# A change to a kernel

A Trainium2 kernel in raw Bass. Each change is traced through the code before it is run; then its result is given, and at the end why.

## The inputs

From the reference program:

~~~python
kernel_name = 'mk_flamingo_gated_d2_seqx_r8_2c9d9b'
~~~

The reference program's inputs, by name, type and shape:

~~~text
x: float32 [2, 512, 128]
ctx_768: float32 [2, 32, 96]
g_xattn: float32 [2]
g_ffn: float32 [2]
L0_xattn_ln1_g: float32 [128]
L0_xattn_ln1_b: float32 [128]
L0_xattn_ln2_g: float32 [96]
L0_xattn_ln2_b: float32 [96]
L0_xattn_Wq: float32 [128, 128]
L0_xattn_bq: float32 [128]
L0_xattn_Wk: float32 [96, 128]
L0_xattn_bk: float32 [128]
L0_xattn_Wv: float32 [96, 128]
L0_xattn_bv: float32 [128]
L0_xattn_Wo: float32 [128, 128]
L0_xattn_bo: float32 [128]
L0_ffn_router_w: float32 [8, 128]
L0_ffn_w1: float32 [8, 128, 128]
L0_ffn_w2: float32 [8, 128, 128]
L1_xattn_Wq: float32 [128, 512]
L1_xattn_Wk: float32 [96, 512]
L1_xattn_Wv: float32 [96, 512]
L1_xattn_Wo: float32 [512, 128]
L1_xattn_bo: float32 [128]
L1_ffn_w_gate: float32 [128, 8]
L1_ffn_b_gate: float32 [8]
L1_ffn_W1: float32 [8, 128, 512]
L1_ffn_b1: float32 [8, 512]
L1_ffn_W2: float32 [8, 512, 128]
L1_ffn_b2: float32 [8, 128]
~~~

## The kernel

This version passes the check below. Parts that the changes do not touch are left out, as marked.

~~~python
import concourse.bass as bass
from concourse import mybir
from contextlib import ExitStack
P = 128
EPS = 1e-05
HALF_RANGE = 2048
ALU = mybir.AluOpType
ACT = mybir.ActivationFunctionType
AX = mybir.AxisListType
F32 = mybir.dt.float32
F16 = mybir.dt.float16
I32 = mybir.dt.int32
# ... lines 13 to 17 left out
def offsets(table):
    at, out = 0, {}
# ... lines 20 to 23 left out
def gated_blocks_kernel(nc, A, out):
    B, N, D = A["x"].shape
    NC, DC = 32, 96
    K = N // P
    T = B * K
    J = B * NC
    X = 8
    H1, HD = 8, 64
    C1 = H1 * HD // P
    F1 = 512
    M1 = F1 // P
    TS = T + X - 1
    S = TS * P
# ... lines 37 to 40 left out
    SC0, SC1 = float(D) ** -0.5, float(HD) ** -0.5
    assert S <= HALF_RANGE
    with ExitStack() as ctx:
        def sb(name, shape, dt=F32):
            return ctx.enter_context(nc.sbuf_tensor(name, shape, dt))
        bank = [ctx.enter_context(nc.psum_tensor(f"bank{i}", [P, 512], F32)) for i in range(8)]
# ... lines 47 to 50 left out
        def E(name, rows=P):
            a, b = eo[name]
            return early[0:rows, a:b]
        def Lt(name, rows=P):
            a, b = lo_[name]
# ... lines 56 to 62 stand in the diff
        st = sb("stats", [P, T, 6])
        mv = sb("mean_var", [P, T, 2])
        va = sb("var_eps", [P, T])
# ... lines 66 to 74 stand in the diff
        cva = sb("ctx_var_eps", [J, 1])
        crs = sb("ctx_rstd", [J, 1])
        c2T = sb("ctx_normT", [DC, J])
# ... lines 78 to 99 stand in the diff
        pr = sb("probs", [P, 2, 512])
        pTh = sb("probsT_hi", [P, 2, 512], F16)
        pTl = sb("probsT_lo", [P, 2, 512], F16)
        mx = sb("row_max", [P, 2, 16])
        sm = sb("row_sum", [P, 2, 16])
        ri = sb("row_inv", [P, 2, 16])
        w0 = sb("w0", [P, 2, X * P])
        w0h = sb("w0_hi", [P, 2, X * P], F16)
        w0l = sb("w0_lo", [P, 2, X * P], F16)
        w1 = sb("w1", [P, 2, X * F1])
        w1h = sb("w1_hi", [P, 2, X * F1], F16)
        w1l = sb("w1_lo", [P, 2, X * F1], F16)
# ... lines 112 to 118 left out
        yg = sb("expert_out", [P, 2, 512])
        lg = sb("logits", [P, T, X])
# ... lines 121 to 126 left out
        gt = sb("expert_gate", [P, T, X])
        zs = sb("denom", [P, T])
# ... lines 129 to 136 left out
        base = sb("base", [P, X])
# ... lines 138 to 145 left out
        iotas = sb("slot_row", [P, S], F16)
        slotc = sb("slot_col", [P, TS])
        zh = sb("z_hi", [P, T, D], F16)
# ... lines 149 to 153 left out
        made = {}
        def s(name):
            if name not in made:
                made[name] = ctx.enter_context(nc.semaphore(name))
            return made[name]
# ... lines 159 to 161 left out
        def half(t, b):
            return t[:, b * K:(b + 1) * K]
# ... lines 164 to 170 stand in the diff
        def on_pool(g, k):
            return k in ((), (), (1, 3, 5, 7), (1, 3, 5, 6, 7), range(T))[g]
# ... lines 173 to 177 left out
        def gather_onehot(eng, g, k):
            a, b = slots(g)
            return eng.tensor_scalar(G[:, k, a:b], iotas[:, a:b], pos[:, k:k + 1], None, ALU.is_equal)
# ... lines 181 to 186 stand in the diff
            sp.dma_start(half(x, 0), tok(A["x"], 0)).then_inc(s("x_in0"), 16)
            sp.dma_start(early[:, eo["wk0"][0]:], A["early"][:, eo["wk0"][0]:]).then_inc(s("weights0_in"), 16)
            sp.dma_start(half(x, 1), tok(A["x"], 1)).then_inc(s("x_in1"), 16)
            sp.dma_start(w0[:, :, :], A["w0"]).then_inc(s("w0_in"), 16)
            sp.dma_start(lay1[:, :, :], A["attn1"]).then_inc(s("attn1_in"), 16)
            sp.dma_start(late[:, :], A["late"]).then_inc(s("late_in"), 16)
            for i in range(2):
                sp.dma_start(w1[:, i, :], A["w1"][:, i, :]).then_inc(s(f"w1_in{i}"), 16)
            sp.dma_start(b12f[:, :], A["b12"]).then_inc(s("b12_in"), 16)
            for b in range(B):
                sp.wait_ge(s("x4"), b + 1)
                sp.dma_start(tok(out, b), half(x, b)).then_inc(s("stored"), 16)
            sp.wait_ge(s("stored"), 16 * B)
# ... lines 200 to 252 stand in the diff
            pool.wait_ge(s("pos"), 1)
            pool.wait_ge(s("w1_lo"), W1S)
# ... lines 255 to 259 left out
        def _(act):
            a = nc.scalar
            act.wait_ge(s("early_in"), 16)
            a.activation(tg[:, :], E("gates"), ACT.Tanh).then_inc(s("tanh"), 1)
# ... lines 264 to 322 stand in the diff
                act.wait_ge(s("gather_ps"), g + 1)
                if g >= 2:
                    act.wait_ge(s("h1_ps"), GROUPS[g - 2][1])
                a.copy(zsh[:, g % 2, 0:b0 - a0], bank[4 + g % 2][:, 0:b0 - a0]).then_inc(s("sorted_hi"), 1)
            sorted_hi(0)
            sorted_hi(1)
            for b in range(B):
                act.wait_ge(s("pos_ps"), b + 1)
                a.copy(posr[:, b * N:(b + 1) * N], bank[b][:, :]).then_inc(s("pos_row"), 1)
            def y1_hi(t):
# ... lines 333 to 335 left out
                a.copy(yhl[:, t % 2, 0, :], y1b[t % 2][:, 0:D]).then_inc(s("y1_hi"), 1)
# ... lines 337 to 347 left out
        def _(pe):
            mm, tr = nc.tensor.matmul, nc.tensor.transpose
            def mm3(out_ap, sh, sl, mh, ml, start=True, stop=True):
                mm(out_ap, sh, mh, start=start, stop=False, skip_group_check=True)
                mm(out_ap, sh, ml, start=False, stop=False, skip_group_check=True)
                return mm(out_ap, sl, mh, start=False, stop=stop, skip_group_check=True)
            pe.wait_ge(s("early_in"), 16)
            pe.wait_ge(s("cz"), 1)
            tr(bank[6][0:DC, 0:J], cz[:, :], ident[0:J, 0:J]).then_inc(s("ctx_tr"), 1)
# ... lines 357 to 359 left out
            mm(bank[7][:, J:2 * J], E("wv0", DC), c2T[:, :], start=True, stop=True).then_inc(s("kv0_ps"), 1)
            def transpose_z(i, b):
                pe.wait_ge(s("z"), i * B + b + 1)
# ... lines 363 to 388 stand in the diff
            for c in range(C1):
                last = mm(bank[4][:, 256 + c * J:256 + (c + 1) * J], lay1[0:DC, 2, c * P:(c + 1) * P], E("ctxT", DC), start=True, stop=True)
            last.then_inc(s("kv1_ps"), 1)
# ... lines 392 to 398 stand in the diff
            pe.wait_ge(s("kv1"), 1)
            for c in range(C1):
                last = mm(bank[5][:, c * P:(c + 1) * P], lay1[:, 0, c * P:(c + 1) * P], kb1[:, c], start=True, stop=True)
            last.then_inc(s("kq1_ps"), 1)
            for b in range(B):
# ... lines 404 to 410 stand in the diff
                pe.wait_ge(s("router"), 1)
                for k in range(K):
                    at = (b * K + k) * X
                    last = mm3(bank[6 + b][:, at:at + X], zTh[:, b, k * P:(k + 1) * P], zTl[:, b, k * P:(k + 1) * P],
# ... lines 415 to 487 stand in the diff
            for k in range(T):
                n = T - k
# ... lines 490 to 517 left out
            def up1(t):
# ... lines 519 to 524 left out
                for c in range(M1):
                    at = bass.ds(e * F1 + c * P, P)
# ... lines 527 to 531 left out
            def down1(t, e):
# ... lines 533 to 535 left out
                for c in range(M1):
                    at = bass.ds(e * F1 + c * P, P)
# ... lines 538 to 564 left out
        def _(dve):
            v = nc.vector
            step = [0]
            def link(ins):
                step[0] += 1
                ins.then_inc(s("dve_step"), 1)
                dve.wait_ge(s("dve_step"), step[0])
            def stats(i, b):
                for k in range(K):
                    last = v.bn_stats(st[:, b * K + k, :], x[:, b * K + k, :])
                link(last)
                for k in range(K):
                    last = v.bn_aggr(mv[:, b * K + k, :], st[:, b * K + k, :])
                link(last)
                if i == 0:
                    v.tensor_scalar(half(va, b), mv[:, b * K:(b + 1) * K, 1], 1.0 + EPS, EPS * EPS, ALU.mult, ALU.add).then_inc(s("var"), 1)
                else:
                    v.tensor_scalar(half(va, b), mv[:, b * K:(b + 1) * K, 1], EPS, None, ALU.add).then_inc(s("var"), 1)
            def apply(i, b):
                dve.wait_ge(s("rstd"), i * B + b + 1)
                for k in range(K):
                    t = b * K + k
                    last = v.tensor_scalar(z[:, t, :], x[:, t, :], mv[:, t, 0:1], rs[:, t:t + 1], ALU.subtract, ALU.mult)
                last.then_inc(s("z"), 1)
            def zT_lo(i, b):
                dve.wait_ge(s("zT_hi"), i * B + b + 1)
                v.tensor_tensor(zTl[:, b, :], bank[b][:, :], zTh[:, b, :], ALU.subtract).then_inc(s("zT_lo"), 1)
            def split(hi, lo, src):
                link(v.tensor_copy(hi, src))
                return v.tensor_tensor(lo, src, hi, ALU.subtract)
# ... lines 595 to 597 left out
            v.tensor_scalar(cva[:, :], cmv[:, 1:2], EPS, None, ALU.add).then_inc(s("cvar"), 1)
            dve.wait_ge(s("crstd"), 1)
            v.tensor_scalar(cz[:, :], E("ctx", J), cmv[:, 0:1], crs[:, 0:1], ALU.subtract, ALU.mult).then_inc(s("cz"), 1)
            dve.wait_ge(s("x_in0"), 16)
            stats(0, 0)
# ... lines 603 to 678 stand in the diff
                dve.wait_ge(s("lg_ps"), i * B + b + 1)
                ps = bank[6 + b][:, b * K * X:(b + 1) * K * X].rearrange("p (t e) -> p t e", t=K)
                if i == 0:
                    link(v.tensor_copy(half(lg, b), ps))
                else:
                    link(v.tensor_tensor(half(lg, b), ps, Lt("b_gate").unsqueeze(1).to_broadcast(full), ALU.add))
                for k in range(K):
                    last = v.max(m8[:, b * K + k, :], lg[:, b * K + k, :])
                link(last)
                shift = lambda: v.tensor_tensor(half(ls, b), half(lg, b), bc(m8[:, b * K:(b + 1) * K, 0], full), ALU.subtract).then_inc(s("lshift"), 1)
                if i == 0:
                    shift()
                for k in range(K):
                    last = v.max_index(i8[:, b * K + k, :], m8[:, b * K + k, :], lg[:, b * K + k, :])
                link(last)
                which = Lt("iota8").unsqueeze(1).to_broadcast(full)
                if i == 1:
                    v.tensor_tensor(half(oh16, b), which, bc(i8[:, b * K:(b + 1) * K, 0], full), ALU.is_equal).then_inc(s("chosen"), 1)
                    shift()
                last = v.tensor_tensor(half(oh, b), which, bc(i8[:, b * K:(b + 1) * K, 0], full), ALU.is_equal)
                if i == 0:
                    link(v.tensor_tensor(half(oh2, b), which, bc(i8[:, b * K:(b + 1) * K, 1], full), ALU.is_equal))
                    link(v.tensor_tensor(half(oh, b), half(oh, b), half(oh2, b), ALU.add))
            def gate_values(i, b):
                full = [P, K, X]
                dve.wait_ge(s("lexp"), i * B + b + 1)
                link(v.tensor_reduce(half(zs, b), half(ex, b), AX.X, ALU.add))
                link(v.reciprocal(half(zs, b), half(zs, b)))
# ... lines 707 to 713 stand in the diff
                dve.wait_ge(s("h_hi"), u + 1)
                v.scalar_tensor_tensor(hl[:, u % 2, :], bank[2 + u % 2][:, :], 0.0, hh[:, u % 2, :], ALU.max, ALU.subtract).then_inc(s("h_lo"), 1)
# ... lines 716 to 745 stand in the diff
                if u == X + 3:
# ... lines 747 to 787 stand in the diff
            rank = bank[7][:, 128:128 + (T + 1) * X].rearrange("p (t e) -> p t e", e=X)
            link(v.tensor_tensor(cmp[:, :, :], bc(rank[:, T, :], [P, X, 8]), Lt("thresholds").rearrange("p (e j) -> p e j", e=X), ALU.is_gt))
# ... lines 790 to 794 left out
            v.tensor_reduce(pos[:, :], pt8[:, :, :], AX.X, ALU.add).then_inc(s("pos"), 1)
            dve.wait_ge(s("pos"), 1)
            dve.wait_ge(s("iotas"), 1)
# ... lines 798 to 801 left out
            dve.wait_ge(s("w1_lo"), W1S)
# ... lines 803 to 813 left out
            def sorted_lo(g):
                a0, b0 = slots(g)
                dve.wait_ge(s("sorted_hi"), g + 1)
                v.tensor_tensor(zsl[:, g % 2, 0:b0 - a0], bank[4 + g % 2][:, 0:b0 - a0], zsh[:, g % 2, 0:b0 - a0], ALU.subtract).then_inc(s("sorted_lo"), 1)
# ... lines 818 to 849 left out
def kernel(**inputs):
# ... lines 851 to 855 left out
    X, M = 8, 4
    def table(columns, parts):
        at, width = offsets(columns)
        out = np.zeros((P, width), np.float32)
        for name, part in parts.items():
            lo, hi = at[name]
# ... lines 862 to 864 left out
    def rows(v, n=P):
        return np.broadcast_to(v.reshape(1, -1), (n, v.size))
# ... lines 867 to 872 left out
    sent = {
        "x": a["x"],
        "early": table(EARLY, {
            "ident": np.eye(P, dtype=np.float32), "ctx": ctx, "ctxT": ctx.T,
# ... lines 877 to 883 stand in the diff
            "before": p[:, None] < p[None, :], "iota8": rows(np.arange(X)),
            "before8": rows(P * (np.arange(X)[None, :] < np.arange(X)[:, None])),
# ... lines 886 to 911 left out
~~~

## The check

Each version is built for the chip and then run in the instruction-level simulator with its race detector on. The run must end, and the outputs must be finite and agree with the reference within bounds. A version can fail by a data race, a semaphore race, a deadlock, NaN or inf, wrong values, a read of memory that it has not written, or a refusal by the build. The simulator fills memory that was never written with NaN and refuses most reads of bytes that still belong to an earlier tile.

## Change 1, to the kernel above

~~~diff
--- before.py
+++ after.py
@@ -56,7 +56,6 @@
             return late[0:rows, a:b]
         ident = E("ident")
         x = sb("x_res", [P, T, D])
-        xb = sb("x_plus_bias", [P, T, D])
         z = sb("z", [P, T, D])
         zTh = sb("zT_hi", [P, B, N], F16)
         zTl = sb("zT_lo", [P, B, N], F16)
@@ -66,9 +65,9 @@
         rs = sb("rstd", [P, T])
         nhalf = sb("minus_half", [P, T])
         mask4g = sb("mask4g", [P, 4])
-        onesf = sb("ones_row", [1, P], F16)
+        ones_row = sb("ones_row", [1, P], F16)
+        ones_row32 = sb("ones_row32", [1, P])
         tg = sb("tanh_gates", [P, 4])
-        bog = sb("bias_gated", [P, 2, D])
         cz = sb("ctx_norm", [J, DC])
         cst = sb("ctx_stats", [J, 6])
         cmv = sb("ctx_mean_var", [J, 2])
@@ -78,22 +77,17 @@
         kT0 = sb("kT0", [P, J])
         vT0 = sb("vT0", [P, B, 4, NC])
         kq0 = sb("kq0", [D, J])
-        kq0g = sb("kq0g", [D, J])
         kq0h = sb("kq0_hi", [D, J], F16)
         kq0l = sb("kq0_lo", [D, J], F16)
-        c0f = sb("score_bias", [1, J])
         c0h = sb("score_bias_hi", [1, B, 4, NC], F16)
         c0l = sb("score_bias_lo", [1, B, 4, NC], F16)
-        vo0 = sb("vo0", [P, B, 4, D])
         vo0h = sb("vo0_hi", [P, B, 4, D], F16)
         vo0l = sb("vo0_lo", [P, B, 4, D], F16)
         lay1 = sb("attn1_weights", [P, 4, 512])
         kb1 = sb("k_blocks", [P, C1, 2, J])
         vb1 = sb("v_blocks", [P, C1, B, 2, NC])
-        kq1 = sb("kq1", [D, B, H1 * NC])
         kq1h = sb("kq1_hi", [D, B, H1 * NC], F16)
         kq1l = sb("kq1_lo", [D, B, H1 * NC], F16)
-        vo1 = sb("vo1", [P, B, 2, D])
         vo1h = sb("vo1_hi", [P, B, 2, D], F16)
         vo1l = sb("vo1_lo", [P, B, 2, D], F16)
         sd = sb("scores_shifted", [P, 2, 512])
@@ -164,7 +158,7 @@
         def bc(a, shape):
             return a.unsqueeze(len(a.shape)).to_broadcast(shape)
         UW = X * P // 2
-        W1S = 8
+        W1S = 16
         w0f, w0hf, w0lf = (t[:, :, :].rearrange("p a n -> p (a n)") for t in (w0, w0h, w0l))
         w1f, w1hf, w1lf = (t[:, :, :].rearrange("p a n -> p (a n)") for t in (w1, w1h, w1l))
         W1W = 2 * X * F1 // W1S
@@ -181,6 +175,15 @@
         def onehots_made(pool_side, g, k):
             return sum(on_pool(i, j) == pool_side for i in range(g + 1) for j in range(T) if (i, j) <= (g, k))
         h1b, y1b = (bank[2], bank[6]), (bank[3], bank[7])
+        W1EARLY = 8
+        def gated_on_act(u):
+            return u >= X - 1 or u % 2 == 1
+        def gated_count(u):
+            return sum(gated_on_act(i) == gated_on_act(u) for i in range(u + 1))
+        score_bank = (bank[6], bank[6], bank[2], bank[3])
+        probs_bank = (bank[7], bank[7], bank[4], bank[5])
+        def out1_ps(q):
+            return bank[q // 2][:, q % 2 * 256:q % 2 * 256 + 2 * D]
         @block.sync
         def _(sp):
             sp.dma_start(early[:, 0:eo["wk0"][0]], A["early"][:, 0:eo["wk0"][0]]).then_inc(s("early_in"), 16)
@@ -200,53 +203,54 @@
         @block.gpsimd
         def _(pool):
             pool.memset(nhalf[:, :], -0.5).then_inc(s("nhalf"), 1)
-            pool.memset(onesf[:, :], 1.0)
+            pool.memset(ones_row[:, :], 1.0)
+            pool.memset(ones_row32[:, :], 1.0)
             pool.memset(ones16[:, :], 1.0).then_inc(s("ones"), 1)
             pool.wait_ge(s("nhalf"), 1)
             pool.wait_ge(s("cvar"), 1)
             pool.tensor_tensor(crs[:, :], cva[:, :], nhalf[0:J, 0:1], ALU.pow).then_inc(s("crstd"), 1)
+            def slot_numbers(i):
+                w = S // 4
+                return pool.iota(iotas[:, i * w:(i + 1) * w], [[1, w]], base=i * w, channel_multiplier=0, allow_small_or_imprecise_dtypes=True)
             def rstd(i, b):
                 pool.wait_ge(s("var"), i * B + b + 1)
                 pool.tensor_tensor(half(rs, b), half(va, b), half(nhalf, b), ALU.pow).then_inc(s("rstd"), 1)
-            def add_bias(i, b):
-                if i == 0:
-                    pool.wait_ge(s("bias_gated"), 1)
-                pool.tensor_tensor(half(xb, b), half(x, b), bog[:, i].unsqueeze(1).to_broadcast([P, K, D]), ALU.add).then_inc(s("xb"), 1)
             def low_part(dst, src, hi, a, n):
                 return pool.tensor_tensor(dst[:, a:a + n], src[:, a:a + n], hi[:, a:a + n], ALU.subtract)
+            def w1_lo(i):
+                pool.wait_ge(s("w1_hi"), i + 1)
+                low_part(w1lf, w1f, w1hf, i * W1W, W1W).then_inc(s("w1_lo"), 1)
+            slot_numbers(0)
             rstd(0, 0)
+            slot_numbers(1)
+            slot_numbers(2)
             rstd(0, 1)
-            add_bias(0, 0)
-            add_bias(0, 1)
+            slot_numbers(3)
+            pool.iota(slotc[:, :], [[P, TS]], base=0, channel_multiplier=1, allow_small_or_imprecise_dtypes=True).then_inc(s("iotas"), 1)
             for i in range(4):
                 pool.wait_ge(s("w0_hi"), i + 1)
                 low_part(w0lf, w0f, w0hf, i * UW, UW).then_inc(s("w0_lo"), 1)
-            pool.iota(iotas[:, :], [[1, S]], base=0, channel_multiplier=0, allow_small_or_imprecise_dtypes=True)
-            pool.iota(slotc[:, :], [[P, TS]], base=0, channel_multiplier=1, allow_small_or_imprecise_dtypes=True).then_inc(s("iotas"), 1)
             rstd(1, 0)
             rstd(1, 1)
+            for i in range(W1EARLY):
+                w1_lo(i)
             def collect(u):
                 b = u // X
-                pool.wait_ge(s("y_gated"), u + 1)
+                pool.wait_ge(s("y_gated_act" if gated_on_act(u) else "y_gated_dve"), gated_count(u))
                 if u:
                     pool.wait_ge(s("x2"), u)
                 pool.tensor_tensor(half(x, b), half(x, b), yg[:, u % 2, :].rearrange("p (k d) -> p k d", k=K), ALU.add).then_inc(s("x2"), 1)
-            for u in range(X):
-                collect(u)
-            for u in range(X, 2 * X):
+            for u in range(2 * X):
                 collect(u)
                 if u == X + 2:
                     rstd(2, 0)
-                    add_bias(1, 0)
+            w1_lo(W1EARLY)
             rstd(2, 1)
-            add_bias(1, 1)
-            for i in range(W1S):
-                pool.wait_ge(s("w1_hi"), i + 1)
-                low_part(w1lf, w1f, w1hf, i * W1W, W1W).then_inc(s("w1_lo"), 1)
-                if i == 3:
+            for i in range(W1EARLY + 1, W1S):
+                w1_lo(i)
+                if i == W1EARLY + 3:
                     rstd(3, 0)
-                if i == 5:
-                    rstd(3, 1)
+            rstd(3, 1)
             for b in range(B):
                 pool.wait_ge(s("z_hi"), b + 1)
                 pool.tensor_tensor(half(zl, b), half(z, b), half(zh, b), ALU.subtract).then_inc(s("z_lo"), 1)
@@ -264,59 +268,121 @@
             def zT_hi(i, b):
                 act.wait_ge(s("zT_ps"), i * B + b + 1)
                 a.copy(zTh[:, b, :], bank[b][:, :]).then_inc(s("zT_hi"), 1)
-            zT_hi(0, 0)
-            zT_hi(0, 1)
-            act.wait_ge(s("w0_in"), 16)
-            for i in range(4):
+            def hi(dst, src, **kw):
+                return a.activation(dst, src, ACT.Copy, **kw)
+            def w0_hi(i):
+                if i == 0:
+                    act.wait_ge(s("w0_in"), 16)
                 a.copy(w0hf[:, i * UW:(i + 1) * UW], w0f[:, i * UW:(i + 1) * UW]).then_inc(s("w0_hi"), 1)
-                if i < 2:
-                    act.wait_ge(s("shift0"), i + 1)
-                    a.activation(pr[:, i, 0:P], sd[:, i, 0:P], ACT.Exp, scale=SC0).then_inc(s("exp0"), 1)
-            for b in range(B):
+            def w1_hi(i):
+                if i % (W1S // 2) == 0:
+                    act.wait_ge(s(f"w1_in{i // (W1S // 2)}"), 16)
+                a.copy(w1hf[:, i * W1W:(i + 1) * W1W], w1f[:, i * W1W:(i + 1) * W1W]).then_inc(s("w1_hi"), 1)
+            def exp0(b):
+                act.wait_ge(s("shift0"), b + 1)
+                a.activation(pr[:, b, 0:P], sd[:, b, 0:P], ACT.Exp, scale=SC0).then_inc(s("exp0"), 1)
+            def probs0_hi(b):
                 act.wait_ge(s("pT0_ps"), b + 1)
                 a.copy(pTh[:, b, 0:P], bank[2 + b][:, P:2 * P]).then_inc(s("pT0_hi"), 1)
-            zT_hi(1, 0)
             def lexp(i, b):
                 act.wait_ge(s("lshift"), i * B + b + 1)
                 a.activation(half(ex, b), half(ls, b), ACT.Exp).then_inc(s("lexp"), 1)
+            zT_hi(0, 0)
+            act.wait_ge(s("kq0_ps"), 1)
+            a.copy(kq0[:, :], bank[5][:, 0:J]).then_inc(s("kq0"), 1)
+            act.wait_ge(s("c0_ps"), 1)
+            a.copy(c0h[:, :, :, :], bank[7][0:1, 256:256 + J].rearrange("p (b j) -> p b j", b=B).unsqueeze(2).to_broadcast([1, B, 4, NC])).then_inc(s("c0_hi"), 1)
+            act.wait_ge(s("mask_gated"), 1)
+            act.wait_ge(s("vo0_ps"), 1)
+            for k in range(K):
+                last = a.activation(vo0h[:, :, k, :], bank[6][:, 0:B * D].rearrange("p (b d) -> p b d", b=B), ACT.Copy, scale=mask4g[:, k:k + 1])
+            last.then_inc(s("vo0_hi"), 1)
+            zT_hi(0, 1)
+            w0_hi(0)
+            exp0(0)
+            w0_hi(1)
+            exp0(1)
+            w0_hi(2)
+            probs0_hi(0)
+            w0_hi(3)
+            probs0_hi(1)
+            act.wait_ge(s("kv1_ps"), 1)
+            for hd in range(2):
+                a.activation(kb1[:, :, hd, :], bank[4][:, 0:256].rearrange("p (c j) -> p c j", c=C1), ACT.Copy, scale=E("mask2")[:, hd:hd + 1])
+            for hd in range(2):
+                last = a.activation(vb1[:, :, :, hd, :], bank[4][:, 256:512].rearrange("p (c b j) -> p c b j", c=C1, b=B), ACT.Copy, scale=E("mask2")[:, hd:hd + 1])
+            last.then_inc(s("kv1"), 1)
+            w1_hi(0)
+            act.wait_ge(s("kq1_ps"), 1)
+            a.copy(kq1h[:, :, :].rearrange("p b (h j) -> p h b j", h=H1), bank[5][:, :].rearrange("p (h b j) -> p h b j", h=H1, b=B)).then_inc(s("kq1_hi"), 1)
+            act.wait_ge(s("vo1_ps"), 1)
+            a.activation(vo1h[:, :, :, :].rearrange("p b g d -> p (b g d)"), bank[4][:, :], ACT.Copy, scale=tg[:, 1:2]).then_inc(s("vo1_hi"), 1)
+            w1_hi(1)
+            zT_hi(1, 0)
+            w1_hi(2)
+            w1_hi(3)
             lexp(0, 0)
             def hidden0(u):
                 act.wait_ge(s("h_ps"), u + 1)
                 if u >= 2:
                     act.wait_ge(s("y_ps"), u - 1)
                 a.activation(hh[:, u % 2, :], bank[2 + u % 2][:, :], ACT.Relu).then_inc(s("h_hi"), 1)
-            done = [0]
-            def w1_hi():
-                i = done[0]
-                done[0] += 1
-                if i % 4 == 0:
-                    act.wait_ge(s(f"w1_in{i // 4}"), 16)
-                a.copy(w1hf[:, i * W1W:(i + 1) * W1W], w1f[:, i * W1W:(i + 1) * W1W]).then_inc(s("w1_hi"), 1)
-            for u in range(2 * X):
-                hidden0(u)
-                if u == 1:
-                    zT_hi(1, 1)
-                if u == 3:
-                    lexp(0, 1)
-                if u in (4, 6, 8, 14):
-                    w1_hi()
-                if u == X + 4:
-                    zT_hi(2, 0)
-            for q in range(T // 2):
+            def gated(u):
+                e, b = u % X, u // X
+                act.wait_ge(s("y_ps"), u + 1)
+                if u >= 2:
+                    act.wait_ge(s("x2"), u - 1)
+                act.wait_ge(s("gates_made"), b + 1)
+                for k in range(K):
+                    last = a.activation(yg[:, u % 2, k * D:(k + 1) * D], bank[4 + u % 2][:, k * D:(k + 1) * D], ACT.Copy, scale=gt[:, b * K + k, e:e + 1])
+                last.then_inc(s("y_gated_act"), 1)
+            def exp1(q):
                 act.wait_ge(s("shift1"), q + 1)
                 a.activation(pr[:, q % 2, :], sd[:, q % 2, :], ACT.Exp, scale=SC1).then_inc(s("exp1"), 1)
-                if q == 0:
-                    zT_hi(2, 1)
-                w1_hi()
+            def probs1_hi(q):
                 act.wait_ge(s("pT1_ps"), q + 1)
                 if q >= 2:
                     act.wait_ge(s("o1_ps"), q - 1)
-                a.copy(pTh[:, q % 2, :], bank[4 + q % 2][:, :]).then_inc(s("pT1_hi"), 1)
-            for b in range(B):
-                zT_hi(3, b)
-            for b in range(B):
+                a.copy(pTh[:, q % 2, :], probs_bank[q][:, :]).then_inc(s("pT1_hi"), 1)
+            def z_hi(b):
                 a.copy(half(zh, b), half(z, b)).then_inc(s("z_hi"), 1)
+            hidden0(0)
+            for u in range(2 * X):
+                if u + 1 < 2 * X:
+                    hidden0(u + 1)
+                if gated_on_act(u):
+                    gated(u)
+                if u == 2:
+                    zT_hi(1, 1)
+                if u == 5:
+                    lexp(0, 1)
+                if u in (0, 1, 3, 4):
+                    w1_hi(4 + (0, 1, 3, 4).index(u))
+                if u == X + 4:
+                    zT_hi(2, 0)
+                if u == X + 6:
+                    exp1(0)
+            w1_hi(8)
+            probs1_hi(0)
+            exp1(1)
+            w1_hi(9)
+            w1_hi(10)
+            probs1_hi(1)
+            w1_hi(11)
+            zT_hi(2, 1)
+            w1_hi(12)
+            w1_hi(13)
+            exp1(2)
+            w1_hi(14)
+            probs1_hi(2)
+            exp1(3)
+            zT_hi(3, 0)
+            w1_hi(15)
+            probs1_hi(3)
+            z_hi(0)
             lexp(1, 0)
+            zT_hi(3, 1)
+            z_hi(1)
             lexp(1, 1)
             def sorted_hi(g):
                 a0, b0 = slots(g)
@@ -363,26 +429,30 @@
                 for k in range(K):
                     last = tr(bank[b][:, k * P:(k + 1) * P], z[:, b * K + k, :], ident[:, :])
                 last.then_inc(s("zT_ps"), 1)
+            def scores0(b):
+                pe.wait_ge(s("zT_lo"), b + 1)
+                pe.wait_ge(s("kq0_lo"), 1)
+                for k in range(K):
+                    mm3(bank[2 + b][:, k * NC:(k + 1) * NC], zTh[:, b, k * P:(k + 1) * P], zTl[:, b, k * P:(k + 1) * P],
+                        kq0h[:, b * NC:(b + 1) * NC], kq0l[:, b * NC:(b + 1) * NC], start=k == 0, stop=False)
+                pe.wait_ge(s("c0_lo"), 1)
+                mm(bank[2 + b][:, 0:P], ones_row[:, :], c0h[0:1, b], start=False, stop=False, skip_group_check=True)
+                mm(bank[2 + b][:, 0:P], ones_row[:, :], c0l[0:1, b], start=False, stop=True, skip_group_check=True).then_inc(s("s0_ps"), 1)
             transpose_z(0, 0)
             pe.wait_ge(s("kv0"), 1)
             mm(bank[5][:, 0:J], E("wq0T"), kT0[:, :], start=True, stop=True).then_inc(s("kq0_ps"), 1)
+            pe.wait_ge(s("ones"), 1)
             for b in range(B):
-                last = mm(bank[6][:, b * D:(b + 1) * D], vT0[:, b], E("wo0"), start=True, stop=True)
+                mm(bank[6][:, b * D:(b + 1) * D], vT0[:, b], E("wo0"), start=True, stop=False, skip_group_check=True)
+                last = mm(bank[6][:, b * D:(b + 1) * D], ones_row32[:, :], E("bo0", 1), start=False, stop=True, skip_group_check=True)
             last.then_inc(s("vo0_ps"), 1)
-            transpose_z(0, 1)
             pe.wait_ge(s("kq0"), 1)
             vec = E("vecs")
             mm(bank[7][0:1, 256:256 + J], vec[:, 1:2], kq0[:, :], start=True, stop=False)
             mm(bank[7][0:1, 256:256 + J], vec[:, 2:3], kT0[:, :], start=False, stop=True).then_inc(s("c0_ps"), 1)
-            pe.wait_ge(s("c0"), 1)
-            for b in range(B):
-                pe.wait_ge(s("zT_lo"), b + 1)
-                mm(bank[2 + b][:, 0:P], onesf[:, :], c0h[0:1, b], start=True, stop=True, skip_group_check=True)
-                mm(bank[2 + b][:, 0:P], onesf[:, :], c0l[0:1, b], start=False, stop=True, skip_group_check=True)
-                for k in range(K):
-                    last = mm3(bank[2 + b][:, k * NC:(k + 1) * NC], zTh[:, b, k * P:(k + 1) * P], zTl[:, b, k * P:(k + 1) * P],
-                               kq0h[:, b * NC:(b + 1) * NC], kq0l[:, b * NC:(b + 1) * NC], start=False)
-                last.then_inc(s("s0_ps"), 1)
+            scores0(0)
+            transpose_z(0, 1)
+            scores0(1)
             pe.wait_ge(s("attn1_in"), 16)
             for c in range(C1):
                 mm(bank[4][:, c * J:(c + 1) * J], lay1[0:DC, 1, c * P:(c + 1) * P], E("ctxT", DC), start=True, stop=True)
@@ -392,7 +462,7 @@
             for b in range(B):
                 pe.wait_ge(s("p0"), b + 1)
                 tr(bank[2 + b][:, P:2 * P], pr[:, b, 0:P], ident[:, :]).then_inc(s("pT0_ps"), 1)
-            pe.wait_ge(s("vo0"), 1)
+            pe.wait_ge(s("vo0_lo"), 1)
             for b in range(B):
                 pe.wait_ge(s("pT0_lo"), b + 1)
                 mm3(bank[b][:, :], pTh[:, b, 0:P], pTl[:, b, 0:P], vo0h[:, b], vo0l[:, b]).then_inc(s("o0_ps"), 1)
@@ -404,7 +474,9 @@
                 for c in range(C1):
                     r = 64 * (c % 2)
                     at = (b * 2 + c // 2) * D
-                    last = mm(bank[4][r:r + 64, at:at + D], vb1[:, c, b], lay1[:, 3, c * P:(c + 1) * P], start=True, stop=True)
+                    last = mm(bank[4][r:r + 64, at:at + D], vb1[:, c, b], lay1[:, 3, c * P:(c + 1) * P], start=True, stop=c > 0, skip_group_check=True)
+                    if c == 0:
+                        mm(bank[4][0:NC, at:at + D], ones_row32[:, 0:NC], E("bo1", 1), start=False, stop=True, skip_group_check=True)
             last.then_inc(s("vo1_ps"), 1)
             def logits(i, b):
                 pe.wait_ge(s("zT_lo"), i * B + b + 1)
@@ -415,73 +487,82 @@
                                rth[:, i // 2 * X:(i // 2 + 1) * X], rtl[:, i // 2 * X:(i // 2 + 1) * X])
                 last.then_inc(s("lg_ps"), 1)
             transpose_z(1, 0)
-            pe.wait_ge(s("vo1"), 1)
             logits(1, 0)
             pe.wait_ge(s("w0_lo"), 4)
+            pe.wait_ge(s("kq1_lo"), 1)
+            pe.wait_ge(s("vo1_lo"), 1)
             def up0(u):
                 e, b = u % X, u // X
                 if u >= 2:
                     pe.wait_ge(s("h_lo"), u - 1)
                 mm3(bank[2 + u % 2][:, :], w0h[:, 0, e * P:(e + 1) * P], w0l[:, 0, e * P:(e + 1) * P], zTh[:, b, :], zTl[:, b, :]).then_inc(s("h_ps"), 1)
+            def y_taken(u):
+                pe.wait_ge(s("y_gated_act" if gated_on_act(u) else "y_gated_dve"), gated_count(u))
             def down0(u):
                 e, b = u % X, u // X
                 pe.wait_ge(s("h_lo"), u + 1)
                 if u >= 2:
-                    pe.wait_ge(s("y_gated"), u - 1)
+                    y_taken(u - 2)
                 for k in range(K):
                     last = mm3(bank[4 + u % 2][:, k * D:(k + 1) * D], hh[:, u % 2, k * P:(k + 1) * P], hl[:, u % 2, k * P:(k + 1) * P],
                                w0h[:, 1, e * P:(e + 1) * P], w0l[:, 1, e * P:(e + 1) * P])
                 last.then_inc(s("y_ps"), 1)
+            def scores1(q):
+                b = q // 2
+                if q == 1:
+                    pe.wait_ge(s("shift1"), 1)
+                pe.wait_ge(s("zT_lo"), 2 * B + b + 1)
+                for v in range(2):
+                    k = (q % 2) * 2 + v
+                    last = mm3(score_bank[q][:, v * 256:(v + 1) * 256], zTh[:, b, k * P:(k + 1) * P], zTl[:, b, k * P:(k + 1) * P], kq1h[:, b], kq1l[:, b])
+                last.then_inc(s("s1_ps"), 1)
+            def turn1(q):
+                pe.wait_ge(s("p1"), q + 1)
+                if q == 1:
+                    pe.wait_ge(s("pT1_lo"), 1)
+                for v in range(4):
+                    last = tr(probs_bank[q][:, v * P:(v + 1) * P], pr[:, q % 2, v * P:(v + 1) * P], ident[:, :])
+                last.then_inc(s("pT1_ps"), 1)
+            def mix1(q):
+                b = q // 2
+                pe.wait_ge(s("pT1_lo"), q + 1)
+                for v in range(2):
+                    for g in range(2):
+                        c = (v * 2 + g) * P
+                        last = mm3(out1_ps(q)[:, v * D:(v + 1) * D], pTh[:, q % 2, c:c + P], pTl[:, q % 2, c:c + P],
+                                   vo1h[:, b, g, :], vo1l[:, b, g, :], start=g == 0, stop=g == 1)
+                last.then_inc(s("o1_ps"), 1)
             up0(0)
             for u in range(2 * X):
                 if u + 1 < 2 * X:
                     up0(u + 1)
+                if u == X + 6:
+                    scores1(0)
                 down0(u)
-                if u == 0:
+                if u == 2:
                     transpose_z(1, 1)
-                if u == 1:
+                if u == 4:
                     logits(1, 1)
-                if u == X + 3:
+                if u == X + 4:
                     transpose_z(2, 0)
-            def scores1(q):
-                b = q // 2
-                if q >= 2:
-                    pe.wait_ge(s("shift1"), q - 1)
-                pe.wait_ge(s("zT_lo"), 2 * B + b + 1)
-                for v in range(2):
-                    k = (q % 2) * 2 + v
-                    last = mm3(bank[2 + q % 2][:, v * 256:(v + 1) * 256], zTh[:, b, k * P:(k + 1) * P], zTl[:, b, k * P:(k + 1) * P], kq1h[:, b], kq1l[:, b])
-                last.then_inc(s("s1_ps"), 1)
-            def turn1(q):
-                pe.wait_ge(s("p1"), q + 1)
-                for v in range(4):
-                    last = tr(bank[4 + q % 2][:, v * P:(v + 1) * P], pr[:, q % 2, v * P:(v + 1) * P], ident[:, :])
-                last.then_inc(s("pT1_ps"), 1)
-            def mix1(q):
-                b = q // 2
-                pe.wait_ge(s("pT1_lo"), q + 1)
-                if q >= 2:
-                    pe.wait_ge(s("x3"), q - 1)
-                for v in range(2):
-                    for g in range(2):
-                        c = (v * 2 + g) * P
-                        last = mm3(bank[6 + q % 2][:, v * D:(v + 1) * D], pTh[:, q % 2, c:c + P], pTl[:, q % 2, c:c + P],
-                                   vo1h[:, b, g, :], vo1l[:, b, g, :], start=g == 0, stop=g == 1)
-                last.then_inc(s("o1_ps"), 1)
-            pe.wait_ge(s("y_gated"), 2 * X)
-            scores1(0)
             scores1(1)
             turn1(0)
+            mix1(0)
+            turn1(1)
+            mix1(1)
+            y_taken(2 * X - 2)
+            y_taken(2 * X - 1)
             transpose_z(2, 1)
-            for q in range(T // 2):
-                if q + 2 < T // 2:
-                    scores1(q + 2)
-                if q + 1 < T // 2:
-                    turn1(q + 1)
-                mix1(q)
-            for b in range(B):
-                transpose_z(3, b)
-                logits(3, b)
+            scores1(2)
+            scores1(3)
+            turn1(2)
+            transpose_z(3, 0)
+            mix1(2)
+            logits(3, 0)
+            turn1(3)
+            mix1(3)
+            transpose_z(3, 1)
+            logits(3, 1)
             rank = bank[7][:, 128:128 + (T + 1) * X]
             pe.wait_ge(s("chosen"), B)
             mm(rank[:, 0:T * X], before16[:, :], oh16[:, :, :], start=True, stop=True, skip_group_check=True)
@@ -603,76 +684,68 @@
             vec = E("vecs")
             dve.wait_ge(s("ctx_tr"), 1)
             v.tensor_scalar(c2T[:, :], bank[6][0:DC, 0:J], vec[0:DC, 5:6], vec[0:DC, 6:7], ALU.mult, ALU.add).then_inc(s("ctx_T"), 1)
+            dve.wait_ge(s("tanh"), 1)
+            v.tensor_scalar(mask4g[:, :], E("mask4"), tg[:, 0:1], None, ALU.mult).then_inc(s("mask_gated"), 1)
             apply(0, 0)
-            dve.wait_ge(s("x_in1"), 16)
-            stats(0, 1)
             dve.wait_ge(s("kv0_ps"), 1)
             v.tensor_scalar(kT0[:, :], bank[7][:, 0:J], vec[:, 3:4], None, ALU.add)
             v.tensor_scalar(vT0[:, :, :, :], bank[7][:, J:2 * J].rearrange("p (b j) -> p b j", b=B).unsqueeze(2).to_broadcast([P, B, 4, NC]),
                             vec[:, 4:5], None, ALU.add).then_inc(s("kv0"), 1)
+            dve.wait_ge(s("x_in1"), 16)
+            stats(0, 1)
+            dve.wait_ge(s("kq0_ps"), 1)
+            link(v.tensor_scalar(kq0h[:, :], bank[5][:, 0:J], vec[:, 0:1], None, ALU.mult))
+            v.scalar_tensor_tensor(kq0l[:, :], bank[5][:, 0:J], vec[:, 0:1], kq0h[:, :], ALU.mult, ALU.subtract).then_inc(s("kq0_lo"), 1)
+            zT_lo(0, 0)
+            dve.wait_ge(s("c0_hi"), 1)
+            v.tensor_tensor(c0l[:, :, :, :], bank[7][0:1, 256:256 + J].rearrange("p (b j) -> p b j", b=B).unsqueeze(2).to_broadcast([1, B, 4, NC]),
+                            c0h[:, :, :, :], ALU.subtract).then_inc(s("c0_lo"), 1)
             apply(0, 1)
-            dve.wait_ge(s("kq0_ps"), 1)
-            v.tensor_copy(kq0[:, :], bank[5][:, 0:J]).then_inc(s("kq0"), 1)
-            link(v.tensor_scalar(kq0g[:, :], bank[5][:, 0:J], vec[:, 0:1], None, ALU.mult))
-            link(split(kq0h[:, :], kq0l[:, :], kq0g[:, :]))
-            dve.wait_ge(s("tanh"), 1)
-            link(v.tensor_scalar(mask4g[:, :], E("mask4"), tg[:, 0:1], None, ALU.mult))
-            dve.wait_ge(s("c0_ps"), 1)
-            link(v.tensor_copy(c0f[:, :], bank[7][0:1, 256:256 + J]))
-            c0b = c0f[:, :].rearrange("p (b j) -> p b j", b=B).unsqueeze(2).to_broadcast([1, B, 4, NC])
-            split(c0h[:, :, :, :], c0l[:, :, :, :], c0b).then_inc(s("c0"), 1)
-            for b in range(B):
-                zT_lo(0, b)
-            dve.wait_ge(s("vo0_ps"), 1)
-            for b in range(B):
-                v.tensor_tensor(vo0[:, b], bank[6][:, b * D:(b + 1) * D].unsqueeze(1).to_broadcast([P, 4, D]),
-                                bc(mask4g[:, :], [P, 4, D]), ALU.mult)
-            for i in range(2):
-                last = v.tensor_scalar(bog[:, i], E(f"bo{i}"), tg[:, i:i + 1], None, ALU.mult)
-            last.then_inc(s("bias_gated"), 1)
-            def softmax(Sc, q, Gr, w, shift, expd, done, count, between=None):
-                sq, pq = (t[:, q, 0:Gr * w].rearrange("p (g w) -> p g w", g=Gr) for t in (sd, pr))
-                m, u, r = mx[:, q, 0:Gr], sm[:, q, 0:Gr], ri[:, q, 0:Gr]
-                link(v.tensor_reduce(m, Sc, AX.X, ALU.max))
-                v.tensor_tensor(sq, Sc, bc(m, [P, Gr, w]), ALU.subtract).then_inc(s(shift), 1)
-                if between:
-                    between()
+            def softmax_shift(Sc, q, Gr, w, shift):
+                sq = sd[:, q, 0:Gr * w].rearrange("p (g w) -> p g w", g=Gr)
+                link(v.tensor_reduce(mx[:, q, 0:Gr], Sc, AX.X, ALU.max))
+                v.tensor_tensor(sq, Sc, bc(mx[:, q, 0:Gr], [P, Gr, w]), ALU.subtract).then_inc(s(shift), 1)
+            def softmax_divide(q, Gr, w, expd, made, count):
+                pq = pr[:, q, 0:Gr * w].rearrange("p (g w) -> p g w", g=Gr)
                 dve.wait_ge(s(expd), count)
-                link(v.tensor_reduce(u, pq, AX.X, ALU.add))
-                link(v.reciprocal(r, u))
-                v.tensor_tensor(pq, pq, bc(r, [P, Gr, w]), ALU.mult).then_inc(s(done), 1)
-            def split_vo0(b):
-                split(vo0h[:, b], vo0l[:, b], vo0[:, b]).then_inc(s("vo0"), 1)
-            for b in range(B):
+                link(v.tensor_reduce(sm[:, q, 0:Gr], pq, AX.X, ALU.add))
+                link(v.reciprocal(ri[:, q, 0:Gr], sm[:, q, 0:Gr]))
+                v.tensor_tensor(pq, pq, bc(ri[:, q, 0:Gr], [P, Gr, w]), ALU.mult).then_inc(s(made), 1)
+            def shift0(b):
                 dve.wait_ge(s("s0_ps"), b + 1)
-                softmax(bank[2 + b][:, 0:P].rearrange("p (k j) -> p k j", k=K), b, K, NC, "shift0", "exp0", "p0", b + 1,
-                        lambda: link(split(vo0h[:, b], vo0l[:, b], vo0[:, b])))
-            v.tensor_copy(mask4g[:, 0:1], mask4g[:, 0:1]).then_inc(s("vo0"), 1)
-            dve.wait_ge(s("kv1_ps"), 1)
-            for hd in range(2):
-                v.tensor_scalar(kb1[:, :, hd, :], bank[4][:, 0:256].rearrange("p (c j) -> p c j", c=C1), E("mask2")[:, hd:hd + 1], None, ALU.mult)
-            for hd in range(2):
-                last = v.tensor_scalar(vb1[:, :, :, hd, :], bank[4][:, 256:512].rearrange("p (c b j) -> p c b j", c=C1, b=B), E("mask2")[:, hd:hd + 1], None, ALU.mult)
-            last.then_inc(s("kv1"), 1)
-            for b in range(B):
+                softmax_shift(bank[2 + b][:, 0:P].rearrange("p (k j) -> p k j", k=K), b, K, NC, "shift0")
+            def probs0_lo(b):
                 dve.wait_ge(s("pT0_hi"), b + 1)
                 v.tensor_tensor(pTl[:, b, 0:P], bank[2 + b][:, P:2 * P], pTh[:, b, 0:P], ALU.subtract).then_inc(s("pT0_lo"), 1)
             def first_out(b):
                 dve.wait_ge(s("o0_ps"), b + 1)
-                dve.wait_ge(s("xb"), b + 1)
-                link(v.tensor_tensor(half(x, b), bank[b][:, :].rearrange("p (k d) -> p k d", k=K), half(xb, b), ALU.add))
-                stats(1, b)
+                link(v.tensor_tensor(half(x, b), bank[b][:, :].rearrange("p (k d) -> p k d", k=K), half(x, b), ALU.add))
+            shift0(0)
+            dve.wait_ge(s("vo0_hi"), 1)
+            for k in range(K):
+                last = v.scalar_tensor_tensor(vo0l[:, :, k, :], bank[6][:, 0:B * D].rearrange("p (b d) -> p b d", b=B), mask4g[:, k:k + 1],
+                                              vo0h[:, :, k, :], ALU.mult, ALU.subtract)
+            last.then_inc(s("vo0_lo"), 1)
+            softmax_divide(0, K, NC, "exp0", "p0", 1)
+            zT_lo(0, 1)
+            shift0(1)
+            probs0_lo(0)
+            softmax_divide(1, K, NC, "exp0", "p0", 2)
             first_out(0)
+            stats(1, 0)
+            probs0_lo(1)
             dve.wait_ge(s("late_in"), 16)
             split(rth[:, :], rtl[:, :], late[:, 0:2 * X]).then_inc(s("router"), 1)
+            apply(1, 0)
             first_out(1)
-            apply(1, 0)
-            dve.wait_ge(s("kq1_ps"), 1)
-            for b in range(B):
-                v.tensor_copy(kq1[:, b].rearrange("p (h j) -> p h j", h=H1), bank[5][:, :].rearrange("p (h b j) -> p h b j", h=H1, b=B)[:, :, b, :])
-            dve.wait_ge(s("vo1_ps"), 1)
-            v.tensor_scalar(vo1[:, :, :, :].rearrange("p b g d -> p (b g d)"), bank[4][:, :], tg[:, 1:2], None, ALU.mult).then_inc(s("vo1"), 1)
+            stats(1, 1)
             zT_lo(1, 0)
+            dve.wait_ge(s("kq1_hi"), 1)
+            v.tensor_tensor(kq1l[:, :, :].rearrange("p b (h j) -> p h b j", h=H1), bank[5][:, :].rearrange("p (h b j) -> p h b j", h=H1, b=B),
+                            kq1h[:, :, :].rearrange("p b (h j) -> p h b j", h=H1), ALU.subtract).then_inc(s("kq1_lo"), 1)
+            dve.wait_ge(s("vo1_hi"), 1)
+            v.scalar_tensor_tensor(vo1l[:, :, :, :].rearrange("p b g d -> p (b g d)"), bank[4][:, :], tg[:, 1:2],
+                                   vo1h[:, :, :, :].rearrange("p b g d -> p (b g d)"), ALU.mult, ALU.subtract).then_inc(s("vo1_lo"), 1)
             apply(1, 1)
             def gate(i, b, kind):
                 full = [P, K, X]
@@ -707,7 +780,7 @@
                 link(v.tensor_scalar(half(zs, b), half(zs, b), tg[:, 2 + i:3 + i], None, ALU.mult))
                 if i == 0:
                     link(v.tensor_tensor(half(gt, b), half(ex, b), half(oh, b), ALU.mult))
-                    link(v.tensor_tensor(half(gt, b), half(gt, b), bc(half(zs, b), full), ALU.mult))
+                    v.tensor_tensor(half(gt, b), half(gt, b), bc(half(zs, b), full), ALU.mult).then_inc(s("gates_made"), 1)
             gate(0, 0, 0)
             gate_values(0, 0)
             def lo0(u):
@@ -716,30 +789,43 @@
             def gated(u):
                 e, b = u % X, u // X
                 dve.wait_ge(s("y_ps"), u + 1)
+                dve.wait_ge(s("gates_made"), b + 1)
                 if u >= 2:
                     dve.wait_ge(s("x2"), u - 1)
                 v.tensor_tensor(yg[:, u % 2, :].rearrange("p (k d) -> p k d", k=K), bank[4 + u % 2][:, :].rearrange("p (k d) -> p k d", k=K),
-                                bc(gt[:, b * K:(b + 1) * K, e], [P, K, D]), ALU.mult).then_inc(s("y_gated"), 1)
+                                bc(gt[:, b * K:(b + 1) * K, e], [P, K, D]), ALU.mult).then_inc(s("y_gated_dve"), 1)
+            def shift1(q):
+                dve.wait_ge(s("s1_ps"), q + 1)
+                if q >= 2:
+                    dve.wait_ge(s("exp1"), q - 1)
+                softmax_shift(score_bank[q][:, :].rearrange("p (g j) -> p g j", j=NC), q % 2, 16, NC, "shift1")
+            def divide1(q):
+                softmax_divide(q % 2, 16, NC, "exp1", "p1", q + 1)
+            def probs1_lo(q):
+                dve.wait_ge(s("pT1_hi"), q + 1)
+                v.tensor_tensor(pTl[:, q % 2, :], probs_bank[q][:, :], pTh[:, q % 2, :], ALU.subtract).then_inc(s("pT1_lo"), 1)
+            def out1(q):
+                dve.wait_ge(s("o1_ps"), q + 1)
+                v.tensor_tensor(x[:, 2 * q:2 * q + 2, :], out1_ps(q).rearrange("p (u d) -> p u d", u=2),
+                                x[:, 2 * q:2 * q + 2, :], ALU.add).then_inc(s("x3"), 1)
             lo0(0)
             for u in range(2 * X):
                 if u + 1 < 2 * X:
                     lo0(u + 1)
-                if u == 1:
+                if not gated_on_act(u):
+                    gated(u)
+                if u == 2:
                     zT_lo(1, 1)
-                if u == 2:
+                if u == 4:
                     gate(0, 1, 0)
+                if u == 5:
                     gate_values(0, 1)
-                if u == 4:
-                    link(split(kq1h[:, :, :], kq1l[:, :, :], kq1[:, :, :]))
-                if u == 5:
-                    link(split(vo1h[:, :, :, :], vo1l[:, :, :, :], vo1[:, :, :, :]))
                 if u == 6:
                     v.tensor_copy(before16[:, :], Lt("before"))
                     v.tensor_copy(ident16[:, :], ident)
                     dve.wait_ge(s("b12_in"), 16)
                     link(v.tensor_copy(b12s[:, :], b12f[:, :]))
                     v.tensor_tensor(b12s[32:BR, :], b12f[32:BR, :], b12s[32:BR, :], ALU.subtract)
-                gated(u)
                 if u == X + 1:
                     dve.wait_ge(s("x2"), X)
                     stats(2, 0)
@@ -747,41 +833,35 @@
                     apply(2, 0)
                 if u == X + 4:
                     zT_lo(2, 0)
+                if u == X + 6:
+                    shift1(0)
+            divide1(0)
             dve.wait_ge(s("x2"), 2 * X)
             stats(2, 1)
-            def lo1(q):
-                dve.wait_ge(s("pT1_hi"), q + 1)
-                v.tensor_tensor(pTl[:, q % 2, :], bank[4 + q % 2][:, :], pTh[:, q % 2, :], ALU.subtract).then_inc(s("pT1_lo"), 1)
-            def out1(q):
-                dve.wait_ge(s("o1_ps"), q + 1)
-                dve.wait_ge(s("xb"), B + q // 2 + 1)
-                v.tensor_tensor(x[:, 2 * q:2 * q + 2, :], bank[6 + q % 2][:, 0:2 * D].rearrange("p (u d) -> p u d", u=2),
-                                xb[:, 2 * q:2 * q + 2, :], ALU.add).then_inc(s("x3"), 1)
-            for q in range(T // 2):
-                dve.wait_ge(s("s1_ps"), q + 1)
-                if q >= 2:
-                    dve.wait_ge(s("pT1_ps"), q - 1)
-                    out1(q - 2)
-                def between():
-                    if q == 0:
-                        apply(2, 1)
-                    if q == 1:
-                        zT_lo(2, 1)
-                    if q:
-                        lo1(q - 1)
-                    if q == 3:
-                        dve.wait_ge(s("x3"), 2)
-                        stats(3, 0)
-                softmax(bank[2 + q % 2][:, :].rearrange("p (g j) -> p g j", j=NC), q % 2, 16, NC, "shift1", "exp1", "p1", q + 1, between)
-            out1(T // 2 - 2)
-            lo1(T // 2 - 1)
+            shift1(1)
+            probs1_lo(0)
+            apply(2, 1)
+            divide1(1)
+            zT_lo(2, 1)
+            out1(0)
+            probs1_lo(1)
+            shift1(2)
+            out1(1)
+            dve.wait_ge(s("x3"), 2)
+            stats(3, 0)
+            divide1(2)
+            shift1(3)
             apply(3, 0)
-            out1(T // 2 - 1)
+            probs1_lo(2)
+            divide1(3)
+            zT_lo(3, 0)
+            out1(2)
+            probs1_lo(3)
+            gate(1, 0, 1)
+            out1(3)
             dve.wait_ge(s("x3"), T // 2)
             stats(3, 1)
-            zT_lo(3, 0)
             apply(3, 1)
-            gate(1, 0, 1)
             zT_lo(3, 1)
             gate(1, 1, 1)
             dve.wait_ge(s("rank_ps"), 1)
@@ -877,7 +957,7 @@
             "gates": rows(np.concatenate([a["g_xattn"], a["g_ffn"]])), "vecs": vecs,
             "mask4": p[:, None] // 32 == np.arange(4), "mask2": p[:, None] // 64 == np.arange(2),
             "wk0": a["L0_xattn_Wk"], "wv0": a["L0_xattn_Wv"], "wq0T": a["L0_xattn_Wq"].T, "wo0": a["L0_xattn_Wo"],
-            "bo0": rows(a["L0_xattn_bo"]), "bo1": rows(a["L1_xattn_bo"]),
+            "bo0": rows(a["L0_xattn_bo"], 1), "bo1": rows(a["L1_xattn_bo"], 1),
         }),
         "late": table(LATE, {
             "routerT": a["L0_ffn_router_w"].T, "w_gate": a["L1_ffn_w_gate"], "b_gate": rows(a["L1_ffn_b_gate"]),
~~~

### Trace

1. Hunks in order.
- Buffers: xb, bog, kq0g, c0f, vo0, kq1 and vo1 go; onesf becomes ones_row, and ones_row32 (fp32) is added.
- W1S goes from 8 to 16. Helpers gated_on_act, gated_count, score_bank (6,6,2,3), probs_bank (7,7,4,5) and out1_ps (banks 0 and 1) are added.
- Pool: the iota is cut into four, add_bias goes, eight w1_lo pieces come early, and collect waits on two semaphores.
- ACT: takes kq0, c0_hi, vo0_hi, kv1, kq1_hi, vo1_hi and part of gated; the tail is re-ordered.
- PE: biases enter by K=1 matmuls; scores0 is re-ordered; layer 1 attention is interleaved, with new banks.
- DVE: lo parts are taken straight from PSUM, softmax is split in two, and the tail is re-ordered.
- Host: bo0 and bo1 fill one row.

2. Do the scores in bank 2 survive the moved bias? `start=k == 0` clears the bank's bits at k=0 only; k=1..3 find clear bits at columns 32..127 and overwrite. The two `ones_row` matmuls over 0:P then find set bits and add. The sums are right.

3. Bank 6, vo0: for b=0, start then the bias with start=False; b=1's start clears bits, but b=0's group is already complete. Each softmax row sums to 1, so one bias in vo0, gated through mask4g, replaces bog. Bank 4, vo1: only c==0 adds bo1, on rows 0:32 (one head), immediately after its own start. The later start at c=2 clears bits, not data. ones_row32 is covered by the `ones` wait, since it is filled on Pool ahead of the memset that increments it.

4. kq0: ACT copies bank[5] after kq0_ps while DVE reads the same columns after the same wait. These are two reads with no write, so neither can change the other's bytes in memory order. The Trainium skill's PSUM page warns that even two readers on one bank × quadrant collide on silicon. Whether the simulator flags reads against reads is not shown; this stays a minor risk.

5. Setup order. ACT reaches zT_hi(0,1) after vo0_hi. PE issues scores0(0), then transpose_z(0,1). scores0(0) needs zT_lo 1, kq0_lo and c0_lo. DVE gives all three before apply(0,1), waiting on kq0_ps, zT_hi 1 and c0_hi, the last two ahead on ACT. No circle here.

6. Gated counts: u=0,2,4,6 are on DVE, counts 1..4; u=1,3,5,7 on ACT, counts 1..4; u=8..15 on ACT, counts 5..12. down0(8) takes y_taken(6), DVE count 4, before rewriting bank 4. yg slot 0 passes from DVE (u=6) to ACT (u=8) under x2 >= 7. gates_made 2 is given at DVE u=5, before ACT needs it at u=8.

7. Main loop, middle trips. At u=5, ACT waits lshift 2 in lexp(0,1); DVE gives it in gate(0,1,0) at u=4, fed by PE logits(1,1) at u=4, which needs zT_lo 4 from DVE u=2. At u=12, PE transposes (2,0) after apply(2,0); rstd 5 comes from Pool after collect(10). Last trips: at u=14, scores1(0) needs zT_lo 5, given at DVE u=12. All of these advance.

8. New banks: scores1(0) writes bank 6 after gate(0,0,0) has read it; turn1(0) writes bank 7 after gate(0,1,0). scores1(2) and (3) write banks 2 and 3 after h_lo 16; turn1(2) and (3) write banks 4 and 5 after y_taken(14) and y_taken(15). These accesses are ordered.

9. Tail, by engine, as printed.
- PE: scores1(1), turn1(0), mix1(0), turn1(1), mix1(1), y_taken(14), y_taken(15), transpose_z(2,1).
- ACT: w1_hi(8), probs1_hi(0), exp1(1), w1_hi(9), w1_hi(10), probs1_hi(1), w1_hi(11), zT_hi(2,1).
- DVE: divide1(0), stats(2,1), shift1(1), probs1_lo(0), apply(2,1), divide1(1), zT_lo(2,1), out1(0), probs1_lo(1).

10. Values through the tail. divide1(0) makes p1 1; turn1(0) makes pT1_ps 1; probs1_hi(0) makes pT1_hi 1; probs1_lo(0) makes pT1_lo 1. mix1(0) runs, o1_ps 1. Pool passes w1_lo(8) and rstd(2,1), so apply(2,1) makes z 6. divide1(1) makes p1 2, turn1(1) makes pT1_ps 2, probs1_hi(1) makes pT1_hi 2.

11. Now mix1(1): `pe.wait_ge(s("pT1_lo"), q + 1)` asks for 2. Can anything but DVE's probs1_lo(1) give the second increment? The only `then_inc(s("pT1_lo"), 1)` is in probs1_lo. That call stands on DVE behind zT_lo(2,1).

12. zT_lo(2,1): `dve.wait_ge(s("zT_hi"), i * B + b + 1)` asks for 2*2+1+1 = 6. Earlier increments are (0,0), (0,1), (1,0), (1,1), (2,0), which is 5. The sixth is ACT's zT_hi(2,1), which waits zT_ps >= 6.

13. zT_ps by the same list stands at 5 until PE's transpose_z(2,1). That is issued after mix1(1) on the PE stream, and a blocked wait holds everything behind it there. The circle closes: PE mix1(1) waits for DVE probs1_lo(1), which stands behind zT_lo(2,1), which waits for ACT zT_hi(2,1), which waits for PE transpose_z(2,1), which stands behind mix1(1). No timing opens it.

14. Remaining places. out1(0) precedes probs1_lo(1), so mix1(1)'s half of bank 0 would be ordered after that read. transpose_z(3,0) waits z 7, behind out1(1). z_hi(0) follows zT_hi(3,0). None of them supplies pT1_lo 2 or zT_ps 6.

15. Weighing: the arithmetic, bank handovers and first loops hold. The shared read of bank 5 is only a possible objection. The circle among PE, DVE and ACT at layer 1's second quarter occurs on every schedule, so the forecast is that the run stops there, with PE held on pT1_lo at 1, DVE on zT_hi at 5 and ACT on zT_ps at 5.

Verdict before the run: it deadlocks (chance of passing: 2 in 100).

### Result

The version failed with a data race.

~~~text
PsumBankConflict: PSUM bank conflict (core 0): DVE READ(bank5) and the earlier Activation READ(bank5) both use PSUM bank 5, partitions 0-31, and nothing orders them: the earlier instruction is Activation instruction #3 and engine DVE is only synchronized with Activation instructions through #1.
Prior Instruction I-214 : ACT TensorCopy wait:S[kq0_ps]>=1 out=[dt.float32@kq0_set:[[64, 128], [1, 64]]] in=[dt.float32@bank5_set:[[512, 128], [1, 64]]]  update:S[kq0]++1
Current Instruction I-3164 : DVE TensorScalarPtr wait:S[kq0_ps]>=1 out=[dt.float16@kq0_hi_set:[[64, 128], [1, 64]]] in=[dt.float32@bank5_set:[[512, 128], [1, 64]], dt.float32@early_set+292:[[1073, 128], [1, 1]]] op0=AluOpType.mult reverse0=False op1=AluOpType.bypass reverse1=False apply_transpose=False is_tensor_scalar_addr=False is_scalar_tensor_tensor=False is_tensor_tensor_scan=False negate_second_output=False  update:S[dve_step]++1
~~~

## Trying a fix

Step 4 found it: DVE I-3164 and Activation I-214 both wait only on `kq0_ps` before reading bank 5. DVE must wait on `kq0`, which Activation's copy increments. Steps 11 to 13's circle also needs `probs1_lo(1)` ahead of `zT_lo(2, 1)`; `W1EARLY = 8` closes another: Pool, `gated(3)`, `w1_hi(6)`.

~~~diff
--- before.py
+++ after.py
@@ -176,5 +176,5 @@
             return sum(on_pool(i, j) == pool_side for i in range(g + 1) for j in range(T) if (i, j) <= (g, k))
         h1b, y1b = (bank[2], bank[6]), (bank[3], bank[7])
-        W1EARLY = 8
+        W1EARLY = 6
         def gated_on_act(u):
             return u >= X - 1 or u % 2 == 1
@@ -694,5 +694,5 @@
             dve.wait_ge(s("x_in1"), 16)
             stats(0, 1)
-            dve.wait_ge(s("kq0_ps"), 1)
+            dve.wait_ge(s("kq0"), 1)
             link(v.tensor_scalar(kq0h[:, :], bank[5][:, 0:J], vec[:, 0:1], None, ALU.mult))
             v.scalar_tensor_tensor(kq0l[:, :], bank[5][:, 0:J], vec[:, 0:1], kq0h[:, :], ALU.mult, ALU.subtract).then_inc(s("kq0_lo"), 1)
@@ -843,7 +843,7 @@
             apply(2, 1)
             divide1(1)
-            zT_lo(2, 1)
             out1(0)
             probs1_lo(1)
+            zT_lo(2, 1)
             shift1(2)
             out1(1)
~~~

DVE's bank 5 reads now follow Activation's. `out1(0)` still precedes `probs1_lo(1)`, so bank 0 stays ordered, and `mix1(1)` gets its count before `transpose_z(2, 1)`. Pool's six early pieces need `w1_hi` at 6, given at u=1 after `gated(1)`, which asks for no `x2`; with eight, Pool held `x2` from `gated(3)`, which stood before `w1_hi(6)`. The remaining risk is a bank conflict or wait in left-out lines; the printed waits otherwise advance. Chance of passing: 82 in 100.

The patched version passed the check.

The patched version passed, which confirms that the three edits together suffice; no run took one alone, so neither circle was shown by a run, and it was not run on a chip. The patch cures the conflict. "DVE must wait on `kq0`" is too strong: ACT could instead wait on `kq0_lo` before its copy. So is "also needs": PE could instead issue `transpose_z(2, 1)` ahead of `mix1(1)`. Given up: two of the eight early `w1_lo` pieces, and `zT_lo(2, 1)` ahead of `out1(0)`.

## Why change 1 failed

Two engines may not use one PSUM bank × quadrant at once, two reads included; the rule is in the Trainium skill's PSUM page. A wait shared with the producer orders neither reader against the other.

Before the change DVE made both reads itself, `v.tensor_copy(kq0[:, :], bank[5][:, 0:J])` and then `kq0g`, so they were not accesses by two engines.

For the two circles the rule is that an engine's blocked wait holds everything behind it on that engine, so no wait may depend on work that stands behind it there or behind a wait, on any engine, for such work.

On a chip an overlap would do harm: the page reports ScalarE read with VectorE read raising `PSUM_COLLISION`, with mostly wrong data for the readers. Whether these two short reads would overlap in time is not run.

The trace in hindsight. Step 4 went wrong. It found the exact pair, then wrote "two reads with no write, so neither can change the other's bytes in memory order" and kept it as "a minor risk". The page it cited says colliding readers mostly get wrong data. The two `kq0_ps` waits, with no DVE wait on `kq0`, settled it before the run. Step 15 then called the read "only a possible objection", although the pair stands in the setup and is met first.

Step 7's "All of these advance" is false on the printed lines. It left out the eight `w1_lo` pieces that stand before `collect(0)` on Pool. `w1_lo(6)` asks for `w1_hi` 7, ACT gives that only after `gated(3)`, and `gated(3)` asks for `x2` 2 from `collect(1)`. So step 15's "first loops hold" falls too, and without the race the run would have stopped there, ahead of the place that the forecast named.

The circle of steps 11 to 13 recounts correctly on the printed lines, but no run reached it.

To carry over. When two engines use one PSUM bank × quadrant, even if both only read, require that a wait or a chain of waits order one access after the completion of the other; a shared wait on the producer orders neither.
